# A change to a kernel

A Trainium2 kernel in Tile for eight cores. Each change is traced through the code before it is run; then its result is given, and at the end why.

## The inputs

From the reference program:

~~~python
kernel_name = 'mk_adaln_attn_ffn_d1_seqx_r4_7d7228'
~~~

The reference program's inputs, by name, type and shape, before any split over the cores:

~~~text
x: bfloat16 [4, 512, 256]
cond_512: bfloat16 [4, 128]
L0_cond_down_project: bfloat16 [256, 64]
L0_cond_down_gamma: bfloat16 [128, 64]
L0_cond_down_beta: bfloat16 [128, 64]
L0_cond_up_project: bfloat16 [64, 256]
L0_cond_up_gamma: bfloat16 [128, 256]
L0_cond_up_beta: bfloat16 [128, 256]
L0_attn_Wp: bfloat16 [256, 40]
L0_attn_bp: bfloat16 [40]
L0_attn_Wv: bfloat16 [256, 256]
L0_attn_Wo: bfloat16 [256, 256]
L0_cond2_W_dec: bfloat16 [128, 7710]
L0_cond2_b_dec: bfloat16 [7710]
L0_cond2_V: bfloat16 [30, 256]
L0_ffn_gate_w: bfloat16 [8, 256]
L0_ffn_expert_w: bfloat16 [8, 256, 256]
~~~

## The kernel

This version passes the check below. Lines that stand in the diff are not repeated here, as marked.

~~~python
import numpy as np
import ml_dtypes
import concourse.bass as bass
import concourse.tile as tile
from concourse import mybir
from concourse.replica_groups import get_cc_xor_peer_info
BF = mybir.dt.bfloat16
F32 = mybir.dt.float32
U32 = mybir.dt.uint32
ACT = mybir.ActivationFunctionType
ALU = mybir.AluOpType
AX = mybir.AxisListType
NEG = -30000.0
ARMS = 128
def input_shard_spec():
    return {
        "x": (("core_a", "core_b"), None, None),
        "L0_ffn_expert_w": (("core_a", "core_b", "hbm"), None, None),
    }
def _features():
    a = np.zeros((128, 4, 128), np.float32)
    for g in range(4):
        for hh in range(2):
            h = 2 * g + hh
            f = 0
            for depth in range(1, 6):
                for node in range(1 << depth):
                    for j in range(depth):
                        bit = (node >> (depth - 1 - j)) & 1
                        row = h * 5 + j + (0 if bit else 40)
                        a[row, g, hh * 64 + f] = 1.0
                    f += 1
    return a.reshape(128, 512)
def _masks():
    i = np.arange(128)[:, None]
    j = np.arange(128)[None, :]
    out = np.zeros((128, 2, 2, 128), np.float32)
    for h in range(2):
        out[:, h, 0, :] = np.where(j <= i, 0.0, NEG)
        out[:, h, 1, :] = np.where((j <= i) if h else (j < i), 0.0, NEG)
    return out.reshape(128, 512)
def kernel(tc, ins, outs):
    nc = tc.nc
    bf = ml_dtypes.bfloat16
    x, cond = ins["x"], ins["cond_512"]
    out = outs[0]
    iota = np.arange(8, dtype=np.float32)[None, :].repeat(128, 0)
    cst_np = np.concatenate([_features(), _masks(), iota], axis=1)
    idn_d = nc.inline_tensor(np.eye(128, dtype=np.float32).astype(bf), name="idn_d")
    cst_d = nc.inline_tensor(cst_np.astype(bf), name="cst_d")
    with (
        tc.sbuf_pool(name="w", bufs=1) as W,
        tc.sbuf_pool(name="pt", bufs=6) as PTP,
        tc.sbuf_pool(name="sm", bufs=4) as SM,
        tc.psum_pool(name="pa", bufs=3) as PA,
        tc.psum_pool(name="pb", bufs=2) as PB,
        tc.psum_pool(name="px", bufs=1) as PX,
        tc.psum_pool(name="pc", bufs=2) as PC,
    ):
        def pa(shape, dt=F32):
            return PA.tile(shape, dt, name="pa_t", tag="pa_t")
        def px(shape, dt=F32):
            return PX.tile(shape, dt, name="px_t", tag="px_t")
        def pb(shape, dt=F32):
            return PB.tile(shape, dt, name="pb_t", tag="pb_t")
        with tc.manual_schedule():
            nc.scalar.preload_act_table_set("natural_log_exp_and_others")
            x_sb = W.tile([128, 2, 2, 256], BF, name="x_sb")
            xv = x[0].rearrange("(hf p par) d -> p hf par d", hf=2, par=2)
            ident_t = W.tile([128, 128], BF, name="ident_t")
            ident = ident_t[:]
            cT = W.tile([128, 4], BF, name="cT")
            gd = W.tile([128, 2, 64], BF, name="gd")
            dp = W.tile([128, 2, 64], BF, name="dp")
            wc = W.tile([128, 2, 336], BF, name="wc")
            gu = W.tile([128, 2, 256], BF, name="gu")
            up = W.tile([128, 256], BF, name="up")
# ... lines 78 to 127 stand in the diff
            wdb = W.tile([128, 2, 128], BF, name="wdb")
            V.memset(wdb[:, :, 64:128], 0.0)
            V.memset(up[64:128, :], 0.0)
            ones = W.tile([128, 128], BF, name="ones")
            V.memset(ones[:], 1.0)
            mk = W.tile([128, 512], BF, name="mk")
            V.memset(mk[:, 0:256], 0.0)
            sgn = W.tile([80, 1], F32, name="sgn")
            V.memset(sgn[:], -1.0)
# ... lines 137 to 161 stand in the diff
            actf = act[:].rearrange("p t q -> p (t q)")
            zv = W.tile([80, 2, 256], F32, name="zv")
            ze = W.tile([80, 2, 256], F32, name="ze")
            lp = W.tile([80, 2, 256], BF, name="lp")
            def down(hf):
                p = pa([128, 256])
                for dt in range(2):
                    T.matmul(p[:], lhsT=wdb[:, dt], rhs=xTs(dt, hf), start=dt == 0, stop=dt == 1)
                return p
            def path_x(hf):
                zp = pa([128, 256])
                for dt in range(2):
                    T.matmul(zp[0:80], lhsT=wc[:, dt, 0:80], rhs=xTs(dt, hf), start=dt == 0, stop=False)
                return zp
# ... lines 176 to 217 stand in the diff
                    T.matmul(p[:], lhsT=ub[:, dt : dt + 1].broadcast_to([128, 128]), rhs=wc[:, dt, n0:n1], start=dt == 0, stop=False)
                for dt in range(2):
                    T.matmul(p[:], lhsT=upT[:, dt], rhs=wg[:, dt, n0:n1], start=False, stop=dt == 1)
                V.tensor_copy(ww[:, n0:n1], p[:])
            ww = W.tile([128, 336], BF, name="ww")
            def values_x(hf):
                p = pb([128, 2, 256])
                for tt in range(2):
                    for dt in range(2):
                        T.matmul(p[:, tt], lhsT=xT[:, dt, 2 * hf + tt], rhs=wc[:, dt, 80:336], start=dt == 0, stop=False)
                    T.matmul(p[:, tt], lhsT=act[:, 2 * hf + tt], rhs=ww[:, 80:336], start=False, stop=True)
                return p
            def values_out(hf, p, copy):
                copy(va[:, 2 * hf : 2 * hf + 2, :, 0:32], p[:].rearrange("p t (h e) -> p t h e", h=8))
            fs = [W.tile([128, 4, 2, 128], BF, name=f"f{hf}") for hf in range(2)]
            def features(hf, gp, copies=True):
                p = pa([128, 2, 256])
                for gg in range(2):
                    g = 2 * gp + gg
                    T.matmul(p[:, gg], lhsT=feat[:, g * 128 : g * 128 + 128], rhs=lp[:, hf], start=True, stop=True)
                S.activation(fs[hf][:, 2 * gp : 2 * gp + 2].rearrange("p g t q -> p g (t q)"), p[:], ACT.Exp, scale=-1.0)
                if copies:
                    queries(hf, gp, P.tensor_copy, hsel_g)
            def queries(hf, gp, copy, sel):
                for hh in range(2):
                    r = hh * 64
                    copy(
# ... lines 245 to 328 stand in the diff
            for hf in range(2):
                P.tensor_copy(xTo[:, :, hf], xT[:, :, 2 * hf : 2 * hf + 2][:, :, bass.ds(hsel_g, 1)].rearrange("p d o q -> p (d o) q"))
            bbr = W.tile([128, 2, 416], BF, name="bbr")
            recv = W.tile([128, 4, 2, 2, 256], BF, name="recv")
            with tc.collective(replica_groups=[list(range(8))], shared_outs=[bbr[:], recv[:]], sems=3) as cc:
                st = {}
                ctxs = {}
                def ctx_tile(qt, half):
                    if (qt, half) not in ctxs:
                        ctxs[qt, half] = PC.tile([128, 8 if qt == 0 else 4, 33], F32, name="ctx", tag="ctx")
# ... lines 339 to 348 stand in the diff
                            T.matmul(p[:, hh], lhsT=qz[:, 0, g, hh], rhs=fs[0][:, g].rearrange("p t q -> p (t q)"), start=True, stop=True)
                        ss = [p[:, 0], p[:, 1]]
                    else:
                        ss = []
                        for hh in range(2):
                            p = pa([128, 512])
                            for hf in range(2):
# ... lines 356 to 385 stand in the diff
                    ctx = ctx_tile(qt, g // 2)
                    first = g == 0 or (qt == 1 and g == 2)
                    for kp, pt in enumerate(st.pop((qt, g))):
                        for hh in range(2):
# ... lines 390 to 396 stand in the diff
                wou = W.tile([128, 2, 40], BF, name="wou")
                woT = W.tile([128, 2, 2, 128], BF, name="woT")
                def wo_transpose():
                    p = px([128, 2, 2, 128], BF)
                    for dt in range(2):
                        for ct in range(2):
                            T.transpose(p[:, dt, ct], wo[:, ct, dt * 128 : dt * 128 + 128], ident)
                    S.copy(woT[:], p[:])
                def gather_u():
                    V.tensor_copy(uu[:], bbr[:, :, bass.ds(bsel * 40, 40)])
                    p = px([128, 2, 40])
                    for ct in range(2):
                        for dt in range(2):
                            T.matmul(p[:, ct], lhsT=woT[:, dt, ct], rhs=uu[:, dt], start=dt == 0, stop=dt == 1)
                    V.tensor_copy(wou[:], p[:])
                def normalize(qt, ct):
                    ctx = ctx_tile(qt, ct)
                    h0 = 4 * ct if qt == 0 else 0
                    rec = SM.tile([128, 4], F32, name="rec")
                    V.reciprocal(rec[:], ctx[:, h0 : h0 + 4, 32])
                    ctn = SM.tile([128, 4, 32], BF, name="ctn")
                    V.tensor_tensor(ctn[:], ctx[:, h0 : h0 + 4, 0:32], rec[:].unsqueeze(2).broadcast_to([128, 4, 32]), ALU.mult)
                    st["ctn", qt, ct] = ctn
                def turn(qt, ct, pp):
                    p = pp([128, 128], BF)
                    T.transpose(p[:], st["ctn", qt, ct][:].rearrange("p h e -> p (h e)"), ident)
                    cxT = SM.tile([128, 128], BF, name="cxT")
# ... lines 424 to 435 stand in the diff
                def out_ctx(qt, ct):
                    T.matmul(st["po", qt][:], lhsT=st["cxT", qt, ct][:], rhs=wo[:, ct], start=False, stop=False)
                def choose(qt):
# ... lines 439 to 468 stand in the diff
                        r = arm.logical % 8
                        if r:
                            to = get_cc_xor_peer_info(arm.logical, r, node_id_4=arm.node_id_4)
                            mask, n, m = to.peer_dma_mask, 0, 0
                            for e in range(16):
                                if mask >> e & 1 and n < 8:
                                    m |= 1 << e
                                    n += 1
                            cc.remote_dma(
                                recv[:, r // 2, qt, r % 2, :], recv[:, 0, qt, 0, :], remote_sem=cc.sems[1 + qt],
                                pid=to.peer_pid, routing_id=to.peer_routing_id, dma_engine_mask=m,
                            )
# ... lines 481 to 553 stand in the diff
~~~

## The check

Each version is built for the chip and then run in the instruction-level simulator with its race detector on. The run must end, and the outputs must be finite and agree with the reference within bounds. A version can fail by a data race, a semaphore race, a deadlock, NaN or inf, wrong values, a read of memory that it has not written, or a refusal by the build. The simulator fills memory that was never written with NaN and refuses most reads of bytes that still belong to an earlier tile. Tile gives a tile its slot at its first write; tiles of one tag take their slots in the order in which the code first writes them, while other ready work may be reordered; a deadlock over slots is found when the kernel is built.

## Change 1, to the kernel above

~~~diff
--- before.py
+++ after.py
@@ -78,50 +78,52 @@
             bpt = W.tile([80, 1], BF, name="bpt")
             feat = W.tile([80, 512], BF, name="feat")
             cst = W.tile([128, 520], BF, name="cst")
-            wd = W.tile([128, 2, 16, 30], BF, name="wd")
+            wd = W.tile([128, 1088], BF, name="wd")
             we = W.tile([128, 2, 256], BF, name="we")
-            v_sb = W.tile([30, 256], BF, name="v_sb")
-            gw = W.tile([8, 256], BF, name="gw")
-            bd = W.tile([16, 2, 30], BF, name="bd")
-            wdl = W.tile([128, 30], BF, name="wdl")
-            bl = W.tile([1, 30], BF, name="bl")
+            vg = W.tile([128, 256], BF, name="vg")
+            bd = W.tile([128, 188], BF, name="bd")
             wo = W.tile([128, 2, 256], BF, name="wo")
             V = nc.vector
             S = nc.scalar
             P = nc.gpsimd
             SP = nc.sync
             T = nc.tensor
-            SP.dma_start(out=cT[:], in_=cond.rearrange("b c -> c b"))
-            S.dma_start(out=gd[:, 0, :], in_=ins["L0_cond_down_gamma"][:, :])
-            SP.dma_start(out=ident, in_=idn_d[:, :])
-            S.dma_start(out=gd[:, 1, :], in_=ins["L0_cond_down_beta"][:, :])
+            junk = W.tile([128, 512], BF, name="junk")
+            def flat(k):
+                return ins[k].rearrange("(t p) h -> p t h", p=128)
+            V.memset(junk[:], 0.0)
+            V.memset(vg[:], 0.0)
+            V.memset(wd[:, 990:1088], 0.0)
             SP.dma_start(out=x_sb[:, 0], in_=xv[:, 0])
-            S.dma_start(out=dp[:], in_=ins["L0_cond_down_project"].rearrange("(t p) h -> p t h", p=128))
+            S.dma_start(out=ident, in_=idn_d[:, :])
+            S.dma_start(out=cT[:], in_=cond.rearrange("b c -> c b"))
+            SP.dma_start(out=dp[:], in_=flat("L0_cond_down_project"))
+            S.dma_start(out=up[0:64, :], in_=ins["L0_cond_up_project"][:, :])
+            SP.dma_start(out=gu[:, 1, :], in_=ins["L0_cond_up_beta"][:, :])
+            S.dma_start(out=wc[:, :, 0:40], in_=flat("L0_attn_Wp"))
             SP.dma_start(out=x_sb[:, 1], in_=xv[:, 1])
-            S.dma_start(out=wc[:, :, 0:40], in_=ins["L0_attn_Wp"].rearrange("(t p) h -> p t h", p=128))
-            SP.dma_start(out=wc[:, :, 80:336], in_=ins["L0_attn_Wv"].rearrange("(t p) h -> p t h", p=128))
+            P.dma_start(out=gd[:, 0, :], in_=ins["L0_cond_down_gamma"][:, :])
+            P.dma_start(out=gd[:, 1, :], in_=ins["L0_cond_down_beta"][:, :])
             P.dma_start(out=gu[:, 0, :], in_=ins["L0_cond_up_gamma"][:, :])
-            P.dma_start(out=gu[:, 1, :], in_=ins["L0_cond_up_beta"][:, :])
-            P.dma_start(out=up[0:64, :], in_=ins["L0_cond_up_project"][:, :])
             bpv = ins["L0_attn_bp"].rearrange("(p o) -> p o", o=1)
             P.dma_start(out=bpt[0:40, :], in_=bpv)
             P.dma_start(out=bpt[40:80, :], in_=bpv)
-            P.dma_start(out=v_sb[:], in_=ins["L0_cond2_V"][:, :])
-            P.dma_start(out=gw[:], in_=ins["L0_ffn_gate_w"][:, :])
-            P.dma_start(out=wdl[:], in_=ins["L0_cond2_W_dec"][:, 7680:7710])
-            P.dma_start(out=bl[:], in_=ins["L0_cond2_b_dec"][7680:7710].rearrange("(o k) -> o k", o=1))
+            P.dma_start(out=vg[0:30, :], in_=ins["L0_cond2_V"][:, :])
+            P.dma_start(out=vg[32:40, :], in_=ins["L0_ffn_gate_w"][:, :])
+            P.dma_start(out=wd[:, 960:990], in_=ins["L0_cond2_W_dec"][:, 7680:7710])
+            SP.dma_start(out=feat[:], in_=cst_d[0:80, 0:512])
+            SP.dma_start(out=we[:], in_=ins["L0_ffn_expert_w"][0].rearrange("(t p) h -> p t h", p=128))
             pid_s = SP.partition_id()
             wdv = ins["L0_cond2_W_dec"][:, 0:7680].rearrange("m (j i k) -> m j i k", j=2, k=30)
-            SP.dma_start(out=wd[:], in_=wdv[:, :, bass.ds(pid_s * 16, 16), :])
+            SP.dma_start(out=wd[:, 0:960].rearrange("m (j i k) -> m j i k", j=2, k=30), in_=wdv[:, :, bass.ds(pid_s * 16, 16), :])
+            SP.dma_start(out=cst[:], in_=cst_d[:, 512:1032])
+            SP.dma_start(out=wc[:, :, 80:336], in_=flat("L0_attn_Wv"))
             bdv = ins["L0_cond2_b_dec"][0:7680].rearrange("(j i k) -> i j k", j=2, k=30)
-            SP.dma_start(out=bd[:], in_=bdv[bass.ds(pid_s * 16, 16), :, :])
-            SP.dma_start(out=feat[:], in_=cst_d[0:80, 0:512])
-            SP.dma_start(out=we[:], in_=ins["L0_ffn_expert_w"][0].rearrange("(t p) h -> p t h", p=128))
-            SP.dma_start(out=cst[:], in_=cst_d[:, 512:1032])
-            SP.dma_start(out=wo[:], in_=ins["L0_attn_Wo"].rearrange("(t p) h -> p t h", p=128))
+            V.memset(bd[:], 0.0)
+            SP.dma_start(out=bd[0:16, 0:60].rearrange("i (j k) -> i j k", j=2), in_=bdv[bass.ds(pid_s * 16, 16), :, :])
+            P.dma_start(out=bd[0:1, 60:90], in_=ins["L0_cond2_b_dec"][7680:7710].rearrange("(o k) -> o k", o=1))
+            SP.dma_start(out=wo[:], in_=flat("L0_attn_Wo"))
             iot = cst[:, 512:520]
-            junk = W.tile([128, 512], BF, name="junk")
-            V.memset(junk[:], 0.0)
             pid_v = V.partition_id()
             bsel = V.snap(pid_v // 2)
             hsel = V.snap(pid_v % 2)
@@ -137,25 +139,30 @@
             V.memset(sgn[0:40], 1.0)
             uul = W.tile([128, 40], BF, name="uul")
             V.memset(uul[:], 0.0)
-            vT = W.tile([128, 2, 32], BF, name="vT")
-            V.memset(vT[:], 0.0)
+            vgT = W.tile([128, 2, 144], BF, name="vgT")
+            V.memset(vgT[:, :, 128:144], 0.0)
+            isx = W.tile([128, 40], BF, name="isx")
+            V.memset(isx[:], 0.0)
+            va = W.tile([128, 4, 8, 33], BF, name="va")
+            V.memset(va[:, :, :, 32:33], 1.0)
+            uT = W.tile([128, 4, 160], BF, name="uT")
+            V.memset(uT[:], 0.0)
             qz = W.tile([128, 2, 4, 2, 128], BF, name="qz")
             P.memset(qz[:, 0], 0.0)
             P.memset(qz[:, 1], 0.0)
-            va = W.tile([128, 4, 8, 33], BF, name="va")
-            P.memset(va[:, :, :, 32:33], 1.0)
+            nident = W.tile([128, 128], BF, name="nident")
             pid_g = P.partition_id()
             def warm(n, cols=512):
                 w = pa([128, 512])
                 for _ in range(n):
                     T.matmul(w[:, 0:cols], lhsT=junk[:, 0:128], rhs=junk[:, 0:cols], start=True, stop=True)
             xT = W.tile([128, 2, 4, 128], BF, name="xT")
-            def transpose_x(hf):
+            def transpose_x(hf, copies=(V.tensor_copy, S.copy)):
                 for dt, pp in ((0, pa), (1, pb)):
                     p = pp([128, 2, 128], BF)
                     for t in range(2):
                         T.transpose(p[:, t], x_sb[:, hf, t, dt * 128 : dt * 128 + 128], ident)
-                    (V.tensor_copy if dt == 0 else S.copy)(xT[:, dt, 2 * hf : 2 * hf + 2], p[:])
+                    copies[dt](xT[:, dt, 2 * hf : 2 * hf + 2], p[:])
             def xTs(dt, hf):
                 return xT[:, dt, 2 * hf : 2 * hf + 2].rearrange("p t q -> p (t q)")
             act = W.tile([128, 4, 128], BF, name="act")
@@ -176,42 +183,17 @@
             def path_act(hf, zp):
                 T.matmul(zp[0:80], lhsT=ww[:, 0:80], rhs=actf[:, hf * 256 : hf * 256 + 256], start=False, stop=True)
                 V.tensor_scalar(zv[:, hf], zp[0:80], bias[:], -40.0, ALU.add, ALU.max)
+            def exp_path(hf):
+                S.activation(ze[:, hf], zv[:, hf], ACT.Exp, scale=-1.0)
             def log_path(hf):
-                S.activation(ze[:, hf], zv[:, hf], ACT.Exp, scale=-1.0)
                 S.activation(lp[:, hf], ze[:, hf], ACT.Ln, bias=1.0)
-            warm(6)
             c_col = W.tile([128, 1], BF, name="c_col")
-            V.tensor_copy(c_col[:], cT[:, bass.ds(bsel, 1)])
-            pg = pb([128, 2, 64])
-            T.matmul(pg[:], lhsT=c_col[:].broadcast_to([128, 128]), rhs=gd[:], start=True, stop=True)
-            nident = W.tile([128, 128], BF, name="nident")
-            V.tensor_scalar(nident[:], ident, -1.0, None, ALU.mult)
-            isx = W.tile([30, 40], BF, name="isx")
-            V.tensor_copy(isx[:, 0:32], ident[0:30, 0:32])
-            warm(1)
-            transpose_x(0)
-            pq = pa([128, 2, 2])
-            for k in range(2):
-                for dt in range(2):
-                    T.matmul(pq[:, k, dt : dt + 1], lhsT=gu[:, k, dt * 128 : dt * 128 + 128], rhs=c_col[:], start=True, stop=True)
-            pu = pb([128, 2, 128], BF)
-            for dt in range(2):
-                T.transpose(pu[:, dt, :], up[:, dt * 128 : dt * 128 + 128], ident)
             wdn = W.tile([128, 2, 64], F32, name="wdn")
-            V.tensor_tensor(wdn[:], dp[:], pg[:, 0:1, :].broadcast_to([128, 2, 64]), ALU.mult)
             ug = W.tile([128, 2], F32, name="ug")
-            V.tensor_copy(ug[:], pq[:, 0])
-            V.tensor_tensor(wdb[:, :, 0:64], wdn[:], pg[:, 1:2, :].broadcast_to([128, 2, 64]), ALU.add)
             ub = W.tile([128, 2], BF, name="ub")
-            V.tensor_copy(ub[:], pq[:, 1])
             upT = W.tile([128, 2, 128], BF, name="upT")
-            S.copy(upT[:], pu[:])
             wg = W.tile([128, 2, 336], BF, name="wg")
-            V.tensor_scalar(wc[:, :, 40:80], wc[:, :, 0:40], -1.0, None, ALU.mult)
-            for dt in range(2):
-                V.tensor_scalar(wg[:, dt, 0:80], wc[:, dt, 0:80], ug[:, dt : dt + 1], None, ALU.mult)
-            d0 = down(0)
-            S.activation(actf[:, 0:256], d0[:], ACT.Relu)
+            bias = W.tile([80, 1], F32, name="bias")
             def up_weights(n0, n1):
                 p = pb([128, n1 - n0])
                 for dt in range(2):
@@ -245,84 +227,106 @@
                         qz[r : r + 62, hf, 2 * gp : 2 * gp + 2, hh], fs[hf][r : r + 62, 2 * gp : 2 * gp + 2, bass.ds(sel, 1), :].rearrange("p g o q -> p (g o) q")
                     )
             hsel_g = P.snap(pid_g % 2)
-            gT = W.tile([128, 2, 8], BF, name="gT")
-            uT = W.tile([30, 33, 4], BF, name="uT")
             weT = W.tile([128, 2, 2, 128], BF, name="weT")
             bb = W.tile([16, 2, 416], BF, name="bb")
             def gate_basis():
-                p = px([128, 2, 40], BF)
+                p = px([128, 2, 128], BF)
                 for ht in range(2):
-                    T.transpose(p[:, ht, 0:30], v_sb[:, ht * 128 : ht * 128 + 128], ident[0:30, 0:30])
+                    T.transpose(p[:, ht], vg[:, ht * 128 : ht * 128 + 128], ident)
+                V.tensor_copy(vgT[:, :, 0:128], p[:])
+            def gate_project():
+                p = px([128, 8])
                 for ht in range(2):
-                    T.transpose(p[:, ht, 32:40], gw[:, ht * 128 : ht * 128 + 128], ident[0:8, 0:8])
-                V.tensor_copy(vT[:, :, 0:30], p[:, :, 0:30])
-                V.tensor_copy(gT[:], p[:, :, 32:40])
-            def gate_project():
-                p = px([30, 8])
-                for ht in range(2):
-                    T.matmul(p[:], lhsT=vT[:, ht, 0:30], rhs=gT[:, ht], start=ht == 0, stop=ht == 1)
-                V.tensor_copy(isx[:, 32:40], p[:])
+                    T.matmul(p[:], lhsT=vgT[:, ht, 0:128], rhs=vgT[:, ht, 32:40], start=ht == 0, stop=ht == 1)
+                V.tensor_copy(isx[0:30, 32:40], p[0:30])
             def expert_transpose():
                 p = px([128, 2, 2, 128], BF)
                 for ht in range(2):
                     for ft in range(2):
                         T.transpose(p[:, ht, ft], we[:, ft, ht * 128 : ht * 128 + 128], ident)
-                S.copy(weT[:], p[:])
-            def decode_u(j, p):
-                if j == 0:
-                    p = px([30, 33, 4])
-                    for jj in range(2):
-                        T.matmul(
-                            p[:, 16 * jj : 16 * jj + 16, :], lhsT=bd[:, jj], rhs=ident[0:16, 0:16].unsqueeze(2).broadcast_to([16, 16, 4]),
-                            start=jj == 0, stop=False, skip_group_check=True,
-                        )
-                    T.matmul(p[:, 32, 0:1], lhsT=bl[:], rhs=ones[0:1, 0:1], start=False, stop=True, skip_group_check=True)
-                    T.matmul(p[:, 32, 0:1], lhsT=wdl[:], rhs=c_col[:], start=False, stop=True, skip_group_check=True)
-                for i in range(16):
-                    T.matmul(p[:, 16 * j + i, :], lhsT=wd[:, j, i], rhs=cT[:], start=False, stop=True, skip_group_check=True)
-                if j == 1:
-                    V.tensor_copy(uT[:, 0:32], p[:, 0:32])
-                    V.tensor_copy(uT[:, 32, 0:1], p[:, 32, 0:1])
+                V.tensor_copy(weT[:], p[:])
+            def decode_u():
+                p = px([128, 33, 4])
+                for i in range(32):
+                    T.matmul(p[:, i, :], lhsT=wd[:, 30 * i : 30 * i + 128], rhs=cT[:], start=i == 0, stop=False, skip_group_check=True)
+                T.matmul(p[:, 32, 0:1], lhsT=wd[:, 960:1088], rhs=c_col[:], start=False, stop=False, skip_group_check=True)
                 return p
+            def decode_bias(p):
+                for jj in range(2):
+                    T.matmul(
+                        p[:, 16 * jj : 16 * jj + 16, :], lhsT=bd[:, 30 * jj : 30 * jj + 128], rhs=ident[:, 0:16].unsqueeze(2).broadcast_to([128, 16, 4]),
+                        start=False, stop=False, skip_group_check=True,
+                    )
+                T.matmul(p[:, 32, :], lhsT=bd[:, 60:188], rhs=ident[:, 0:1].broadcast_to([128, 4]), start=False, stop=True, skip_group_check=True)
+                V.tensor_copy(uT[:, :, 0:33], p[:].rearrange("k i b -> k b i"))
             def finish_u():
-                p = px([16, 8, 40])
+                p = px([128, 8, 40])
                 for j in range(2):
                     for b in range(4):
-                        T.matmul(p[:, 4 * j + b], lhsT=uT[:, 16 * j : 16 * j + 16, b], rhs=isx[:], start=True, stop=True)
-                S.copy(bb[:, :, 0:160].rearrange("p j (b k) -> p j b k", b=4), p[:].rearrange("p (j b) k -> p j b k", j=2))
+                        T.matmul(p[:, 4 * j + b], lhsT=uT[:, b, 16 * j : 16 * j + 128], rhs=isx[:], start=True, stop=True)
+                S.copy(bb[:, :, 0:160].rearrange("p j (b k) -> p j b k", b=4), p[0:16].rearrange("p (j b) k -> p j b k", j=2))
             def bias_u():
-                p = px([1, 40])
-                T.matmul(p[:], lhsT=uT[:, 32, 0:1], rhs=isx[:], start=True, stop=True)
-                S.copy(uul[0:1, :], p[:])
+                p = px([128, 40])
+                T.matmul(p[:], lhsT=uT[:, 0, 32:160], rhs=isx[:], start=True, stop=True)
+                S.copy(uul[0:1, :], p[0:1])
             def finish_g():
-                p = px([16, 2, 256])
+                p = px([128, 2, 256])
                 for j in range(2):
+                    n = 128 - 16 * j
                     for ht in range(2):
-                        T.matmul(p[:, j], lhsT=vT[:, ht, 16 * j : 16 * j + 16], rhs=weT[:, ht].rearrange("p a b -> p (a b)"), start=ht == 0, stop=False)
-                    T.matmul(p[:, j], lhsT=ident[0:30, 16 * j : 16 * j + 16], rhs=v_sb[:], start=False, stop=True)
-                S.copy(bb[:, :, 160:416], p[:])
+                        T.matmul(p[:, j], lhsT=vgT[:, ht, 16 * j : 16 * j + 128], rhs=weT[:, ht].rearrange("p a b -> p (a b)"), start=ht == 0, stop=False, skip_group_check=True)
+                    T.matmul(p[0:n, j], lhsT=ident[:, 16 * j : 128], rhs=vg[:], start=False, stop=True, skip_group_check=True)
+                S.copy(bb[:, :, 160:416], p[0:16])
+            warm(5)
+            V.tensor_copy(c_col[:], cT[:, bass.ds(bsel, 1)])
+            transpose_x(0)
+            pg0 = pb([128, 64])
+            T.matmul(pg0[:], lhsT=c_col[:].broadcast_to([128, 128]), rhs=gd[:, 0], start=True, stop=True)
+            pg1 = px([128, 64])
+            T.matmul(pg1[:], lhsT=c_col[:].broadcast_to([128, 128]), rhs=gd[:, 1], start=True, stop=True)
+            V.tensor_tensor(wdn[:], dp[:], pg0[:].unsqueeze(1).broadcast_to([128, 2, 64]), ALU.mult)
+            V.tensor_tensor(wdb[:, :, 0:64], wdn[:], pg1[:].unsqueeze(1).broadcast_to([128, 2, 64]), ALU.add)
+            warm(1)
+            d0 = down(0)
+            pu = pb([128, 2, 128], BF)
+            for dt in range(2):
+                T.transpose(pu[:, dt, :], up[:, dt * 128 : dt * 128 + 128], ident)
+            S.copy(upT[:], pu[:])
+            S.activation(actf[:, 0:256], d0[:], ACT.Relu)
+            pq = px([128, 2, 2])
+            for k in range(2):
+                for dt in range(2):
+                    T.matmul(pq[:, k, dt : dt + 1], lhsT=gu[:, k, dt * 128 : dt * 128 + 128], rhs=c_col[:], start=True, stop=True)
+            V.tensor_copy(ug[:], pq[:, 0])
+            V.tensor_copy(ub[:], pq[:, 1])
+            V.tensor_scalar(wc[:, :, 40:80], wc[:, :, 0:40], -1.0, None, ALU.mult)
+            for dt in range(2):
+                V.tensor_scalar(wg[:, dt, 0:80], wc[:, dt, 0:80], ug[:, dt : dt + 1], None, ALU.mult)
             z0 = path_x(0)
             up_weights(0, 80)
-            bias = W.tile([80, 1], F32, name="bias")
             V.tensor_tensor(bias[:], bpt[:], sgn[:], ALU.mult)
-            transpose_x(1)
-            gate_basis()
+            transpose_x(1, (S.copy, V.tensor_copy))
             path_act(0, z0)
             d1 = down(1)
-            V.tensor_scalar(actf[:, 256:512], d1[:], 0.0, None, ALU.max)
+            S.activation(actf[:, 256:512], d1[:], ACT.Relu)
+            z1 = path_x(1)
+            exp_path(0)
             log_path(0)
-            z1 = path_x(1)
+            path_act(1, z1)
+            exp_path(1)
+            gate_basis()
+            V.tensor_copy(isx[0:30, 0:32], ident[0:30, 0:32])
+            expert_transpose()
+            features(0, 0, False)
+            log_path(1)
+            features(0, 1, False)
             gate_project()
             for dt in range(2):
                 V.tensor_scalar(wg[:, dt, 80:336], wc[:, dt, 80:336], ug[:, dt : dt + 1], None, ALU.mult)
-            pd = decode_u(0, None)
-            path_act(1, z1)
-            features(0, 0, False)
-            features(0, 1, False)
-            decode_u(1, pd)
+            V.tensor_copy(mk[:, 256:512].unsqueeze(1), cst[:, 0:512].rearrange("p (h k) -> p h k", h=2)[:, bass.ds(hsel, 1)])
+            V.tensor_scalar(nident[:], ident, -1.0, None, ALU.mult)
             up_weights(80, 336)
-            log_path(1)
-            V.tensor_copy(mk[:, 256:512].unsqueeze(1), cst[:, 0:512].rearrange("p (h k) -> p h k", h=2)[:, bass.ds(hsel, 1)])
+            pd = decode_u()
             xo = W.tile([128, 2, 256], BF, name="xo")
             P.tensor_copy(xo[:].unsqueeze(2), x_sb[:, :, bass.ds(hsel_g, 1), :])
             xTo = W.tile([128, 2, 2, 128], BF, name="xTo")
@@ -339,10 +343,9 @@
                         if qt == 0:
                             ctxs[0, 1] = ctxs[0, 0]
                     return ctxs[qt, half]
-                def score(qt, g):
-                    mx = SM.tile([128, 2], F32, name="mx")
-                    ml = SM.tile([128, 2, 3, 128], BF, name="ml")
-                    jk = SM.tile([128, 512], BF, name="jk")
+                def score(qt, g, by=None):
+                    mx = SM.tile([128, 2], F32 if by else BF, name="mx" if by else "mxb")
+                    jk = PTP.tile([128, 2, 512], BF, name="jk")
                     if qt == 0:
                         p = pa([128, 2, 256])
                         for hh in range(2):
@@ -356,30 +359,34 @@
                                 T.matmul(p[:, hf * 256 : hf * 256 + 256], lhsT=qz[:, 1, g, hh], rhs=fs[hf][:, g].rearrange("p t q -> p (t q)"), start=True, stop=True)
                             ss.append(p[:])
                     m0 = 256 if qt == 0 else 0
-                    a = 1 if qt == 0 else 0
                     for hh in range(2):
                         V.tensor_tensor_reduce(
-                            out=jk[:, m0:512], in0=ss[hh], in1=mk[:, m0:512], scale=1.0, scalar=-1e30, op0=ALU.add, op1=ALU.max, accum_out=mx[:, hh : hh + 1]
+                            out=jk[:, hh, m0:512], in0=ss[hh], in1=mk[:, m0:512], scale=-0.2, scalar=1e30, op0=ALU.add, op1=ALU.min, accum_out=mx[:, hh : hh + 1]
                         )
-                        (P if hh == 0 else V).tensor_scalar(
-                            ml[:, hh, a:3].rearrange("p t k -> p (t k)"), mk[:, 128 * a + 128 : 512], -1.0, mx[:, hh : hh + 1], ALU.mult, ALU.add
-                        )
-                    st[qt, g] = ml
+                    if by:
+                        jm = PTP.tile([128, 2, 512], BF, name="jm")
+                        for hh in range(2):
+                            by.tensor_scalar(jm[:, hh, m0:512], jk[:, hh, m0:512], mx[:, hh : hh + 1], None, ALU.subtract)
+                        st[qt, g] = jm, None
+                    else:
+                        st[qt, g] = jk, mx
                 def probs(qt, g):
-                    ml = st[qt, g]
+                    jk, mx = st[qt, g]
                     pts = []
                     for kp in range(qt + 1):
                         tp = pb([128, 2, 2, 128])
-                        for tt in range(2):
-                            T.matmul(tp[:, tt], lhsT=fs[kp][:, g, tt], rhs=qz[:, qt, g], start=tt == 0, stop=False, skip_group_check=True)
+                        k0 = 256 * kp + (256 if qt == 0 else 0)
                         for hh in range(2):
-                            if kp == qt:
-                                for tt in range(2):
-                                    T.matmul(tp[:, tt, hh], lhsT=ml[:, hh, 1 + tt], rhs=nident[:], start=False, stop=True, skip_group_check=True)
-                            else:
-                                T.matmul(tp[:, :, hh], lhsT=ml[:, hh, 0], rhs=nident[:].unsqueeze(1).broadcast_to([128, 2, 128]), start=False, stop=True, skip_group_check=True)
+                            for tt in range(2):
+                                k = k0 + 128 * tt
+                                T.matmul(tp[:, hh, tt], lhsT=jk[:, hh, k : k + 128], rhs=ident, start=hh + tt == 0, stop=mx is None, skip_group_check=True)
+                            if mx is not None:
+                                T.matmul(
+                                    tp[:, hh], lhsT=mx[:, hh : hh + 1].broadcast_to([128, 128]), rhs=nident[:].unsqueeze(1).broadcast_to([128, 2, 128]),
+                                    start=False, stop=True, skip_group_check=True,
+                                )
                         pt = PTP.tile([128, 2, 2, 128], BF, name="pt")
-                        S.activation(pt[:], tp[:], ACT.Exp, scale=0.2)
+                        S.activation(pt[:], tp[:], ACT.Exp, scale=-1.0)
                         pts.append(pt)
                     st[qt, g] = pts
                 def context(qt, g):
@@ -390,7 +397,7 @@
                             h = 2 * g + hh - (4 * (g // 2) if qt else 0)
                             for tt in range(2):
                                 T.matmul(
-                                    ctx[:, h], lhsT=pt[:, tt, hh], rhs=va[:, 2 * kp + tt, 2 * g + hh],
+                                    ctx[:, h], lhsT=pt[:, hh, tt], rhs=va[:, 2 * kp + tt, 2 * g + hh],
                                     start=first and hh + kp + tt == 0, stop=kp == qt and tt == 1, skip_group_check=True,
                                 )
                 uu = W.tile([128, 2, 40], BF, name="uu")
@@ -424,12 +431,27 @@
                     S.copy(cxT[:], p[:])
                     st["cxT", qt, ct] = cxT
                 def scores_x(qt, pp):
-                    zs = st["zs", qt] = pp([128, 40])
-                    T.matmul(zs[:], lhsT=ones[:], rhs=uul[:], start=True, stop=False)
+                    zs = st["zs", qt] = pp([128, 8])
+                    T.matmul(zs[:], lhsT=ones[:], rhs=uul[:, 32:40], start=True, stop=False)
                     for dt in range(2):
-                        T.matmul(zs[:], lhsT=xTo[:, dt, qt], rhs=uu[:, dt], start=False, stop=False)
+                        T.matmul(zs[:], lhsT=xTo[:, dt, qt], rhs=uu[:, dt, 32:40], start=False, stop=False)
                 def scores_ctx(qt, ct):
-                    T.matmul(st["zs", qt][:], lhsT=st["cxT", qt, ct][:], rhs=wou[:, ct], start=False, stop=ct == 1)
+                    T.matmul(st["zs", qt][:], lhsT=st["cxT", qt, ct][:], rhs=wou[:, ct, 32:40], start=False, stop=ct == 1)
+                def spread(a, j):
+                    return a[:, 16 * j : 16 * j + 16].unsqueeze(1).broadcast_to([128, 8, 16])
+                def basis_x(qt, pp):
+                    zr = st["zr", qt] = pp([128, 2, 128])
+                    for j in range(2):
+                        T.matmul(zr[:, j], lhsT=spread(uul, j), rhs=ones[:], start=j == 0, stop=False, skip_group_check=True)
+                        for dt in range(2):
+                            T.matmul(zr[:, j], lhsT=spread(uu[:, dt], j), rhs=xTo[:, dt, qt], start=False, stop=False, skip_group_check=True)
+                def basis_ctx(qt, ct):
+                    zr = st["zr", qt]
+                    for j in range(2):
+                        T.matmul(zr[:, j], lhsT=spread(wou[:, ct], j), rhs=st["cxT", qt, ct][:], start=False, stop=ct == 1, skip_group_check=True)
+                    if ct == 1:
+                        zrs = st["zrs", qt] = SM.tile([128, 2, 128], BF, name="zrs")
+                        S.copy(zrs[:], zr[:])
                 def out_x(qt, pp):
                     po = st["po", qt] = pp([128, 256])
                     T.matmul(po[:], lhsT=ident, rhs=xo[:, qt], start=True, stop=False)
@@ -439,30 +461,20 @@
                     zs = st["zs", qt]
                     top = SM.tile([128, 8], F32, name="top")
                     idx = SM.tile([128, 8], U32, name="idx")
-                    V.max(top[:], zs[:, 32:40])
-                    V.max_index(idx[:], top[:], zs[:, 32:40])
-                    eq = SM.tile([128, 8], BF, name="eq")
-                    V.tensor_tensor(eq[:], iot, idx[:, 0:1].broadcast_to([128, 8]), ALU.is_equal)
-                    zz = SM.tile([128, 2, 8, 16], BF, name="zz")
-                    V.tensor_tensor(
-                        zz[:], eq[:].unsqueeze(1).unsqueeze(3).broadcast_to([128, 2, 8, 16]),
-                        zs[:, 0:32].rearrange("p (j k) -> p j k", j=2).unsqueeze(2).broadcast_to([128, 2, 8, 16]), ALU.mult,
-                    )
-                    st["zz", qt] = zz
+                    V.max(top[:], zs[:])
+                    V.max_index(idx[:], top[:], zs[:])
+                    eq = st["eq", qt] = SM.tile([128, 8, 16], BF, name="eq")
+                    V.tensor_tensor(eq[:], iot.unsqueeze(2).broadcast_to([128, 8, 16]), idx[:, 0:1].unsqueeze(2).broadcast_to([128, 8, 16]), ALU.is_equal)
                 def turn_zz(qt, pp):
-                    p = pp([128, 2, 128], BF)
-                    for j in range(2):
-                        T.transpose(p[:, j], st["zz", qt][:, j].rearrange("p e k -> p (e k)"), ident)
-                    zzT = SM.tile([128, 2, 128], BF, name="zzT")
-                    S.copy(zzT[:], p[:])
-                    st["zzT", qt] = zzT
+                    p = pp([128, 128], BF)
+                    T.transpose(p[:], st["eq", qt][:].rearrange("p e k -> p (e k)"), ident)
+                    zzT = st["zzT", qt] = SM.tile([128, 2, 128], BF, name="zzT")
+                    V.tensor_tensor(zzT[:], st["zrs", qt][:], p[:].unsqueeze(1).broadcast_to([128, 2, 128]), ALU.mult)
                 def expert(qt):
                     zzT, po = st["zzT", qt], st["po", qt]
                     for j in range(2):
                         T.matmul(po[:], lhsT=zzT[:, j], rhs=bbr[:, j, 160:416], start=False, stop=j == 1)
-                    osb = recv[:, 0, qt, 0]
-                    V.tensor_copy(osb[:, 0:128], po[:, 0:128])
-                    S.copy(osb[:, 128:256], po[:, 128:256])
+                    V.tensor_copy(recv[:, 0, qt, 0], po[:])
                 ov = out.rearrange("b (q p par) d -> p b q par d", q=2, par=2)
                 def send(qt):
                     for arm in tc.SwitchCoreId([mybir.EngineType.Pool, mybir.EngineType.SP], n=ARMS):
@@ -481,73 +493,82 @@
                         else:
                             cc.wait_inc(cc.sems[1 + qt], 7 * 8, acquire=[recv[:]])
                             nc.sync.dma_start(out=ov[:, :, qt], in_=recv[:, :, qt])
+                VC, SC = V.tensor_copy, S.copy
+                queries(0, 0, VC, hsel)
+                score(0, 0)
+                score(0, 1, V)
+                features(1, 0, False)
+                queries(0, 1, P.tensor_copy, hsel_g)
                 v0 = values_x(0)
-                queries(0, 0, V.tensor_copy, hsel)
-                score(0, 0)
-                values_out(0, v0, S.copy)
-                score(0, 1)
-                queries(0, 1, V.tensor_copy, hsel)
-                features(1, 0)
-                expert_transpose()
-                score(0, 2)
+                score(0, 2, P)
+                decode_bias(pd)
+                values_out(0, v0, SC)
                 probs(0, 0)
+                queries(1, 0, P.tensor_copy, hsel_g)
+                score(0, 3, P)
+                context(0, 0)
+                probs(0, 1)
+                features(1, 1, False)
+                finish_u()
                 v1 = values_x(1)
-                finish_u()
-                features(1, 1)
-                probs(0, 1)
-                bias_u()
-                context(0, 0)
-                score(0, 3)
-                values_out(1, v1, V.tensor_copy)
+                values_out(1, v1, SC)
+                context(0, 1)
+                queries(1, 1, P.tensor_copy, hsel_g)
+                probs(0, 2)
+                score(1, 0, P)
                 finish_g()
-                probs(0, 2)
+                context(0, 2)
+                probs(0, 3)
                 inc = cc.remote_dma_broadcast_einops(
                     bbr[:].rearrange("p j f -> p (j f)"), bb[:].rearrange("p j f -> p (j f)"), remote_sem=cc.sems[0], repeat="R p f -> S (R p) f"
                 )
-                context(0, 1)
-                score(1, 0)
-                probs(0, 3)
-                context(0, 2)
+                score(1, 1, P)
+                bias_u()
+                context(0, 3)
+                normalize(0, 0)
+                normalize(0, 1)
+                probs(1, 0)
                 wo_transpose()
-                score(1, 1)
-                probs(1, 0)
-                context(0, 3)
-                score(1, 2)
+                score(1, 2, P)
+                turn(0, 0, px)
+                context(1, 0)
+                turn(0, 1, px)
                 cc.wait_inc(cc.sems[0], inc, acquire=[bbr[:]])
                 gather_u()
-                normalize(0, 0)
-                normalize(0, 1)
                 probs(1, 1)
-                context(1, 0)
                 score(1, 3)
-                turn(0, 0, px)
-                turn(0, 1, px)
-                probs(1, 2)
-                context(1, 1)
                 scores_x(0, px)
                 scores_ctx(0, 0)
                 scores_ctx(0, 1)
+                context(1, 1)
                 choose(0)
                 normalize(1, 0)
+                probs(1, 2)
+                basis_x(0, px)
+                basis_ctx(0, 0)
+                basis_ctx(0, 1)
+                context(1, 2)
                 probs(1, 3)
-                turn_zz(0, px)
+                turn(1, 0, pa)
+                turn_zz(0, pa)
                 out_x(0, px)
                 out_ctx(0, 0)
                 out_ctx(0, 1)
-                turn(1, 0, pa)
-                scores_x(1, pb)
-                scores_ctx(1, 0)
-                out_x(1, pa)
-                out_ctx(1, 0)
-                context(1, 2)
-                expert(0)
-                send(0)
                 context(1, 3)
                 normalize(1, 1)
                 turn(1, 1, pa)
+                expert(0)
+                send(0)
+                scores_x(1, pb)
+                scores_ctx(1, 0)
+                basis_x(1, pb)
+                basis_ctx(1, 0)
                 scores_ctx(1, 1)
+                choose(1)
+                basis_ctx(1, 1)
+                out_x(1, pa)
+                out_ctx(1, 0)
                 out_ctx(1, 1)
-                choose(1)
                 turn_zz(1, pb)
                 expert(1)
                 send(1)
~~~

### Trace

1. The hunks, in order.
 - Loads: `wd` becomes [128,1088], `vg` [128,256] replaces `v_sb`/`gw`, and `bd` becomes [128,188] and absorbs `bl`. The DMAs move among SP, S and P, and `junk` moves up.
 - Constants: `vgT`, `isx` [128,40], `uT` [128,4,160], `nident`; the `va` memset moves to V; `transpose_x` takes `copies`.
 - The `log_path` split, and the prologue moved below the helper definitions.
 - `gate_basis`, `gate_project`, `decode_u`, `decode_bias`, `finish_u`, `bias_u`, `finish_g`: all padded to 128 rows, tag `px_t`.
 - `score`/`probs`: `jk`, `jm` in PTP, `mx`/`mxb`, `tp` in pb.
 - `scores_x` narrowed to 8 columns; `basis_x`/`basis_ctx` new; `choose`, `turn_zz`, `expert` rewritten.
 - A new call order at the end.

2. Who writes the padded bytes? The last slice read by `wd[:, 30 * i : 30 * i + 128]` is i=31, columns 930..1057. Columns 0:960 come from the SP DMA, 960:990 from the P DMA, and 990:1088 from `V.memset(wd[:, 990:1088], 0.0)`. The slice 960:1088 has the same cover. `vg` is zeroed before rows 0:30 and 32:40 are loaded. `bd` is zeroed before its two disjoint DMAs; its slices end at 128, 158 and 188. Every byte has a writer.

3. Does `decode_u` accumulate correctly? Its tile holds 33*4*4 = 528 bytes, one bank. Only i=0 has `start`, which clears the written-bits of the bank on all four quadrants; the Trainium skill's PSUM page says that a matmul without that flag overwrites where the bit is clear. So i=1..31 and element (32,0) overwrite. In `decode_bias` columns 0:128 add, (32,0) adds, and (32,1..3) overwrite. `bd` row i against `ident[:, 0:16]` gives b[i,k], and the last matmul gives `bd[0, 60+k]`. All 132 columns are written before the copy to `uT`.

4. Rows 30..127 of that tile hold the neighbouring weights' products. Do they leak? `finish_u` contracts over those rows against `isx`, which is zero outside rows 0:30 because of `V.memset(isx[:], 0.0)`; the garbage is finite, so it contributes 0. The columns of `uT` read run to 16+128=144, and `bias_u` runs to 160; the memset covers both. Output row 0 is `uT[:, 0, 32]`. Harmless.

5. `finish_g`: j=1 reads `vgT` columns 16..143; 128:144 are zeroed. Its ht=0 `start` clears the bits of j=0, but j=0 is finished and its data stays. `ident[:, 16:128]` has 112 columns into `p[0:112, 1]`, adding vg[16+r]; r=14 and 15 give the zero rows 30 and 31. Only rows 0:16 are copied, 2 KiB in one bank. `gate_project` uses columns 32:40 of `vgT`, the gate rows. Matches the old result.

6. `score`: `jk` is now -0.2*(s+mask) and the running minimum starts at 1e30, the negated form of the old maximum. That reading rests on scale being applied before the reduction. A mask of -30000 becomes +6000, finite in bf16. On the `by` route the subtraction `jk - mx` is on P or V with SBUF operands only and an F32 [128,1] scalar, so GpSimd touches no PSUM.

7. Is a bf16 `mx` (`mxb`) a fault? The operation is a minimum, so nothing is summed; rounding is monotone, so the rounded minimum equals the smallest rounded `jk`. Whether the builder refuses a bf16 `accum_out` is not shown, and the Trainium skill does not say. It stays as a risk without evidence.

8. `probs`, qt=0: k0=256, slices 256:384 and 384:512, the part written with m0=256. qt=1: kp=0 reads 0 and 128, kp=1 reads 256 and 384. The matmul with `ident` transposes `jk`. Without `by`, `mx` broadcast over 128 columns against `nident` adds -mx[q] in both tt blocks, whose bits were already set. `scale=-1.0` gives exp(0.2(s-max)). `tp` is now [hh,tt] and `context` reads `pt[:, hh, tt]`. Consistent.

9. Slots of PTP, 6 per tag. `jk` leads `probs` by a few scores: (0,0), (0,1), (0,2) precede probs(0,0). `pt` for qt=1 uses two per g, and each context follows soon. The `mx` buffers (4) are read at once in `score`. No slot cycle.

10. px has one slot. `pg1` is read before `pq` is written. `pd` is opened by `decode_u` and closed by `decode_bias`; between them stand queries, scores (pa), features (pa) and `values_x` (pb), no px. Later: `finish_u`, `finish_g`, `bias_u`, `wo_transpose`, two turns, `gather_u`, zs(0), then zr(0) after `choose(0)`, then po(0) after `basis_ctx(0, 1)` copies zr. po(0) stays open to `expert(0)`; the calls between use pa and pc. No later tile asks for px.

11. pb has two slots: v0 is copied before probs(0,0), v1 similarly. At the end zs(1) and zr(1) fill both, and `turn_zz(1, pb)` comes after `choose(1)` and `basis_ctx(1, 1)` have read them. pa has three: z0 is open while `transpose_x(1)` takes one and d1 follows; z1 then needs only earlier ones freed. The third pc tile, ctx(1,1), first written by context(1,2), follows both normalizations of qt=0. No deadlock.

12. `basis_x`: `spread` repeats 16 columns eight times, so zr[(e k), j, q] is the old zs[q, 16j+k]. Its lone `start` is on j=0; j=1 starts on clear bits. `eq` [128,8,16] transposed has the same row order, and `zzT` multiplies one SBUF input with one PSUM input, legal for VectorE. `choose` reads the 8 gate columns. `uu` and `wou` come from `gather_u`, earlier.

13. Moved reads. queries(0,0) precedes scores 0 and 1, queries(0,1) score(0,2), queries(1,0) score(1,0), queries(1,1) score(1,2). `ww[:, 80:336]` and `nident` precede the first use. Both halves of `bb` and the P broadcast are in order: finish_u, finish_g, broadcast. The `cc.wait_inc` stays before `gather_u`, and the semaphores are unchanged. `recv` is now written by one V copy instead of V and S in the same bank.

14. Weighing: no certain fault appears. The riskiest new access is the padded contraction in `finish_u`, closed by `V.memset(isx[:], 0.0)` and the memsets of `wd`, `bd` and `uT`. What remains is the bf16 minimum output and rounding of `jk` in bf16, where scores scaled by 0.2 limit the error. The forecast is that the version passes.

Verdict before the run: it passes the check (chance of passing: 77 in 100).

### Result

The version was refused by the build.

~~~text
AssertionError: matmul: the stationary operand (lhsT) lowers to [[40, 128], [0, 8], [1, 16]], which must be a [K, M] pattern with exactly one free dimension (got 3 dims including the partition dim); slice or rearrange lhsT so its free dims merge (the compiler back end: "RHS AP can only have one free dimension")
~~~

## Trying a fix

The build accepts a stationary operand [K, M] with exactly one free dimension. The message's [[40, 128], [0, 8], [1, 16]] is `spread(uul, j)`: row step 40 from `uul` [128, 40], 8 repeats at step 0, then 16 columns at step 1. Steps 0 and 1 cannot merge into a single stride over 128 columns. The change's new `spread` returns this view, and `basis_x` passes it as `lhsT`. The same slip stands in `spread(uu[:, dt], j)` and, in `basis_ctx`, `spread(wou[:, ct], j)`, whose rows step by 80. A repair can lay the eightfold repetition out as real bytes. `gather_u` is the place, since `uul` is finished by then and `uu` and `wou` are written there, before either `basis_x` call; both query halves can share the result.

~~~diff
--- before.py
+++ after.py
@@ -417,4 +417,8 @@
                             T.matmul(p[:, ct], lhsT=woT[:, dt, ct], rhs=uu[:, dt], start=dt == 0, stop=dt == 1)
                     V.tensor_copy(wou[:], p[:])
+                    spread(0, uul[:, 0:32])
+                    for t in range(2):
+                        spread(1 + t, uu[:, t, 0:32])
+                        spread(3 + t, wou[:, t, 0:32])
                 def normalize(qt, ct):
                     ctx = ctx_tile(qt, ct)
@@ -438,16 +442,20 @@
                 def scores_ctx(qt, ct):
                     T.matmul(st["zs", qt][:], lhsT=st["cxT", qt, ct][:], rhs=wou[:, ct, 32:40], start=False, stop=ct == 1)
-                def spread(a, j):
-                    return a[:, 16 * j : 16 * j + 16].unsqueeze(1).broadcast_to([128, 8, 16])
+                spr = W.tile([128, 5, 2, 128], BF, name="spr")
+                def spread(i, a):
+                    V.tensor_copy(
+                        spr[:, i].rearrange("p j (e k) -> p j e k", e=8),
+                        a.rearrange("p (j k) -> p j k", j=2).unsqueeze(2).broadcast_to([128, 2, 8, 16]),
+                    )
                 def basis_x(qt, pp):
                     zr = st["zr", qt] = pp([128, 2, 128])
                     for j in range(2):
-                        T.matmul(zr[:, j], lhsT=spread(uul, j), rhs=ones[:], start=j == 0, stop=False, skip_group_check=True)
+                        T.matmul(zr[:, j], lhsT=spr[:, 0, j], rhs=ones[:], start=j == 0, stop=False, skip_group_check=True)
                         for dt in range(2):
-                            T.matmul(zr[:, j], lhsT=spread(uu[:, dt], j), rhs=xTo[:, dt, qt], start=False, stop=False, skip_group_check=True)
+                            T.matmul(zr[:, j], lhsT=spr[:, 1 + dt, j], rhs=xTo[:, dt, qt], start=False, stop=False, skip_group_check=True)
                 def basis_ctx(qt, ct):
                     zr = st["zr", qt]
                     for j in range(2):
-                        T.matmul(zr[:, j], lhsT=spread(wou[:, ct], j), rhs=st["cxT", qt, ct][:], start=False, stop=ct == 1, skip_group_check=True)
+                        T.matmul(zr[:, j], lhsT=spr[:, 3 + ct, j], rhs=st["cxT", qt, ct][:], start=False, stop=ct == 1, skip_group_check=True)
                     if ct == 1:
                         zrs = st["zrs", qt] = SM.tile([128, 2, 128], BF, name="zrs")
~~~

Each `spr[:, i, j]` is 128 contiguous columns, so it has one free dimension, with the (e k) order that `eq` has after its transpose. The five copies stay in SBUF, have three free dimensions and write all of `spr`, which adds 2560 bytes per partition and no PSUM slot. The values are those of the refused view. The remaining risk is a second fault that this refusal hid, chiefly the bf16 `accum_out` or rounding of the scores. Chance of passing: 80 in 100.

The patched version passed the check.

The run confirms that the copied-out operands clear the refusal and that the rest of change 1, the bf16 `mx` included, passes the check; the patched version was not run on a chip. The patch cures the fault for the check. It gives up the view without storage: `spr` takes 2560 bytes per partition and five VectorE copies in `gather_u`. All three `spread` uses are mended, and the printed lines show no other such operand.

## Why change 1 failed

The build's message states the rule: a stationary operand is a [K, M] pattern with exactly one free dimension. A broadcast as such is allowed: `c_col[:].broadcast_to([128, 128])` repeats a single column and has one free dimension. Before the change the basis columns of `uul`, `uu` and `wou` were on the moving side, as in `rhs=uul[:]`, and the repetition over the experts was made on their products, the columns `zs[:, 0:32]`, as a broadcast input of the VectorE product in `choose`, where the rule does not apply.

On a chip. The build refuses this version, so no program exists and nothing reaches a chip.

The trace in hindsight. Step 12 went wrong. It took `spread` as a layout, "`spread` repeats 16 columns eight times", followed the row order through `eq` and `zzT`, and checked operand legality only for the VectorE product. It never wrote down the lowered pattern of the matmul's lhsT. Every other stationary operand in the printed code has one free dimension, `lhsT=qz[:, 0, g, hh]` and `lhsT=mx[:, hh : hh + 1].broadcast_to([128, 128])` among them, while multi-dimensional patterns such as `rhs=nident[:].unsqueeze(1).broadcast_to([128, 2, 128])` stand on the moving side.

Step 7's doubt about a bf16 `accum_out` did not come true: the patched version keeps it and passes. Step 10 correctly found no px use between `decode_u` and `decode_bias`; step 9's "No slot cycle" rested on a short account rather than a full count, though no slot deadlock showed. Step 9 also said that the `mx` buffers are read at once in `score`. That holds only with `by`; without it, as in `score(0, 0)` and `score(1, 3)`, the tile is `mxb`, and `probs` reads it. Only these two calls take an `mxb` tile and the pool has four slots per tag, so that error changes nothing. Step 14 inherited the omission of step 12: it found no certain fault and named the padded contraction in `finish_u` as the riskiest access.

To carry over. When a change feeds a matmul a broadcast view as lhsT, write out its [step, count] pairs and merge the free dimensions that merge: the build takes exactly one there. A repeated multi-column slice such as this one has to be copied out first or used on the moving side, while a single repeated column passes.
